# A change to a kernel

A Trainium2 kernel in Tile. Each change is traced through the code before it is run; then its result is given, and at the end why.

## The inputs

From the reference program:

~~~python
kernel_name = 'mk_adaln_ffn_d2_seqx_r4_fc2c5a'
~~~

The reference program's inputs, by name, type and shape:

~~~text
x: float32 [128, 64, 256]
cond_1024: float32 [128, 256]
L0_cond_W: float32 [256, 512]
L0_cond_b: float32 [256]
L0_cond_alpha: float32 [256]
L0_ffn_clip_x: float32 [1]
L0_ffn_clip_down: float32 [1]
L0_ffn_w_gate: float32 [704, 256]
L0_ffn_w_up: float32 [704, 256]
L0_ffn_w_down: float32 [256, 704]
L1_cond_w_q: float32 [256, 256]
L1_cond_b_q: float32 [256]
L1_cond_w_k: float32 [256, 256]
L1_cond_b_k: float32 [256]
L1_cond_w_v: float32 [256, 256]
L1_cond_b_v: float32 [256]
L1_cond_w_o: float32 [256, 256]
L1_cond_b_o: float32 [256]
L1_cond_w_f1: float32 [256, 1024]
L1_cond_b_f1: float32 [1024]
L1_cond_w_f2: float32 [1024, 256]
L1_cond_b_f2: float32 [256]
L1_cond_w_ada: float32 [256, 1536]
L1_cond_b_ada: float32 [1536]
L1_ffn_weight: float32 [256, 256]
L1_ffn_bias: float32 [256]
~~~

## The kernel

This version passes the check below. Parts that the changes do not touch are left out, as marked.

~~~python
import math
from contextlib import ExitStack, nullcontext
import numpy as np
import concourse.bass as bass
import concourse.tile as tile
from concourse import mybir
from concourse.masks import make_identity
from concourse._compat import with_exitstack
F32 = mybir.dt.float32
F32R = mybir.dt.float32r
BF16 = mybir.dt.bfloat16
I8 = mybir.dt.int8
F8 = mybir.dt.float8e4
AF = mybir.ActivationFunctionType
ALU = mybir.AluOpType
AX = mybir.AxisListType
PSUM = bass.MemoryType.PSUM
DRAM = bass.MemoryType.DRAM
P = 128
B, T, D = 128, 64, 256
NT = B * T
NTILE = NT // P
IF = 704
FF = 1024
H, HD = 16, 16
HV = HD + 1
QMAX = 127.0
EPS = 1e-7
EPS2 = EPS * EPS
TINY = 1e-15
ARTANH = (1.0 / 7.0, 1.0 / 5.0, 1.0 / 3.0)
TANH = (-17.0 / 315.0, 2.0 / 15.0, -1.0 / 3.0)
MAX_T = float(np.float32(1.0 - 1e-5))
R = 0.5 * math.log((1.0 + MAX_T) / (1.0 - MAX_T))
MAGIC = 12582912.0
GN = 4 * P
NG = NT // GN
AR = 8
TS = 4
CFG = {'rnd': 'S', 'ef': 8, 'fill': {'x1a': 'V', 'mod0': 'V'}, 'hold': [3, 0], 'mk': 2, 'raw': 1, 'mv': 6, 'xs': 3, 'la': 3, 'sb': 7, 'qks': 'GGGG', 'deq': 'VV', 'first': 1000, 'hb': 2, 'q_h': 'P', 'q_x1': 'P', 'q_xr': 'P', 'q_ot': 'P', 'q_out': 'P', 'q_ada': 'P', 'room': [[0.3, 0.3, 0.55], [0.5, 0.4, 0.2]], 'qv': 64, 'p1': 'GVGVGVGV', 'x1': 3, 'u1': 16, 'u2': 6, 'qkv': 2, 'sq': 1, 'uT1': 2, 'uT2': 2, 'qM': 2, 'kT': 2, 'e': 4, 'oT': 1, 'yT': 1, 'hq': 2, 'hl': 2, 'xr': 1, 'ot': 2, 'ada00': 2, 'ada02': 2, 'ada10': 2, 'ada12': 4, 'dn': 1, 'qk': 2, 'sc': 2, 'ao': 1, 'ml': 1, 'fp': 1, 'mod0': 'GGGV', 'mod1': 'VVVV', 'sqm0': 'SSSS', 'sqm1': 'SSSS', 'su0': 'VVVV', 'su1': 'VGVG', 'q8': 'GGGGGG', 'hqc': 'SSSVVV', 'qm': 'SSSS', 'x1a': 'GV', 'gate0': 'GGGG', 'gate1': 'GGGG', 'yb': 'GG', 'va': 'GGGG', 'sqt': 'SSSS', 'sqg': 'SSSS', 'sqo': 'SSVS', 'f2e': 'SSSS', 'early': 0, 'q8f': 'VVVVVV', 'hqf': 'SSSVVV', 'fl': 1, 'un': 2, 'jsu': 1, 'LA': 5, 'LM': 3, 'tl': 6, 'ord': 1, 'xt': 3, 'q_xt': 'P'}
GT = 4
NGR = NTILE // GT
LA, LM = CFG["LA"], CFG["LM"]
def _beta(a, b):
    return math.exp(math.lgamma(a) + math.lgamma(b) - math.lgamma(a + b))
RATIO = _beta(HD / 2, 0.5) / _beta(D / 2, 0.5)
def bc_in(ap, n):
    return ap.unsqueeze(2).broadcast_to((ap.shape[0], ap.shape[1], n))
def bc_out(ap, n):
    return ap.unsqueeze(1).broadcast_to((ap.shape[0], n, ap.shape[1]))
@with_exitstack
def tile_kernel(ctx, tc, a, out):
    nc = tc.nc
    V, S, G_, PE = nc.vector, nc.scalar, nc.gpsimd, nc.tensor
    dma = nc.sync.dma_start
    x_tok = a["x"].rearrange("b t d -> (b t) d").rearrange("(n p) d -> p n d", p=P)
    out_tok = out.rearrange("b t d -> (b t) d").rearrange("(n p) d -> p n d", p=P)
    const = ctx.enter_context(tc.tile_pool(name="const", bufs=1))
    dram = ctx.enter_context(tc.tile_pool(name="dram", bufs=1, space=DRAM))
    ada_d = dram.tile([B, AR, 6 * D], F32, name="ada_d")
    h_d = dram.tile([NG, 5, P, GN], F32, name="h_d")
    hr_d = dram.tile([NG // 2, P, GN], F32, name="hr_d")
    x1_d = dram.tile([P, NTILE, D], F32, name="x1_d")
    ident = const.tile([P, P], F32, name="ident")
    make_identity(nc, ident)
    def turn(dst, src):
        PE.transpose(dst, src, ident[: src.shape[0], : src.shape[0]])
    ones = const.tile([P, P], F32, name="ones")
    V.memset(ones, 1.0)
    ones3 = const.tile([P, 3, P], BF16, name="ones3")
# ... lines 71 to 73 left out
    mhead = const.tile([P, 4], F32, name="mhead")
    V.tensor_reduce(mhead, ident.rearrange("p (j v d) -> p v j d", v=4, d=HD), AX.XY, ALU.add)
    wt = ctx.enter_context(tc.tile_pool(name="wt", bufs=1))
    wqkv = wt.tile([P, 2, 2, 3 * D], F32R, name="wqkv")
    wm = wt.tile([P, 2, 2, 2 * D], F32R, name="wm")
    wo = wt.tile([P, 2, D], F32, name="wo")
    wfT = wt.tile([P, 2, D], F32, name="wfT")
    wdT = wt.tile([P, 6, D], BF16, name="wdT")
    bo = wt.tile([P, D], F32, name="bo")
    bf2 = wt.tile([P, D], F32, name="bf2")
    bb2 = wt.tile([P, 1], F32, name="bb2")
    rows3 = wt.tile([P, 2 * D], BF16, name="rows3")
    V.memset(rows3, 0.0)
    sdh = wt.tile([P, D], F32, name="sdh")
    cu = wt.tile([P, 1], F32, name="cu")
    ep = ctx.enter_context(tc.tile_pool(name="ep", bufs=1))
    def split(dst, src):
        hi, lo = dst
        S.copy(hi, src)
        G_.tensor_tensor(lo, src, hi.bitcast(F32), ALU.subtract)
    def pmax(pool, ps, dst, src):
        pt = ps.tile([P, 512], F32, name="pt", tag="pt")
        turn(pt[:1, :P], src)
        m = pool.tile([1, 1], F32, name="pmx", tag="pmx", bufs=2)
        V.tensor_reduce(m, pt[:1, :P], AX.X, ALU.max)
        pt = ps.tile([P, 512], F32, name="pt", tag="pt")
        PE.matmul(pt[:, :1], lhsT=ones[:1, :], rhs=m, start=True, stop=True)
        V.tensor_copy(dst, pt[:, :1])
    with ExitStack() as l0:
        fpool = l0.enter_context(tc.tile_pool(name="ffn0", bufs=1, side="right"))
        wgT = fpool.tile([P, 2, IF], BF16, name="wgT")
        wuT = fpool.tile([P, 2, IF], BF16, name="wuT")
        s_g = fpool.tile([P, 6], F32, name="s_g")
        s_u = fpool.tile([P, 6], F32, name="s_u")
        sd_bc = fpool.tile([P, D], F32, name="sd_bc")
        sx = fpool.tile([P, 1], F32, name="sx")
        sig = fpool.tile([P, 2], F32, name="sig")
        sgx = fpool.tile([P, 6], F32, name="sgx")
        sux = fpool.tile([P, 6], F32, name="sux")
        am = fpool.tile([P, 6, NG], F32, name="am")
        am1 = fpool.tile([P, 2], F32, name="am1")
        hs_ = l0.enter_context(ExitStack())
        hpool = hs_.enter_context(tc.tile_pool(name="hs", bufs=1, side="right"))
        with ExitStack() as sc_:
            hsT = hpool.tile([P, 2, T, B], F32, name="hsT")
            hmax = hpool.tile([P, T], F32, name="hmax")
            setup = sc_.enter_context(tc.tile_pool(name="setup", bufs=1))
            wk = sc_.enter_context(tc.tile_pool(name="scan", bufs=3))
            ps_t = sc_.enter_context(tc.tile_pool(name="ps_t", bufs=3, space=PSUM))
            ps_z = sc_.enter_context(tc.tile_pool(name="ps_z", bufs=2, space=PSUM))
            WT = setup.tile([P, 4, D], F32, name="WT")
            dma(out=WT, in_=a["c_WT"].rearrange("(k p) n -> p k n", p=P))
            h0T = setup.tile([P, 2, B], F32, name="h0T")
            dma(out=h0T, in_=a["condT"].rearrange("(c p) b -> p c b", p=P))
            alpha = setup.tile([P, 2], F32, name="alpha")
            dma(out=alpha, in_=a["c_alphaT"])
            leak = setup.tile([P, 2], F32, name="leak")
            V.tensor_scalar(leak, alpha, -1.0, 1.0, ALU.mult, ALU.add)
            xT = a["xT"].rearrange("(c p) t b -> p c (t b)", p=P)
            xts = []
            def load_x(n):
                t = wk.tile([P, 2, TS * B], F32, name="xt", tag="xt", bufs=3)
                dma(out=t, in_=xT[:, :, n * TS * B : (n + 1) * TS * B])
                xts.append(t)
            load_x(0)
            def split3(src, n_, e):
                out = []
                for i in range(3):
                    part = setup.tile([n_, src.shape[1]], BF16, name=f"s3p{i}", tag=f"s3p{n_}{src.shape[1]}{i}")
                    e.tensor_copy(part, src)
                    if i < 2:
                        e.tensor_tensor(src, src, part, ALU.subtract)
                    out.append(part)
                return out
            gate3 = setup.tile([P, D], BF16, name="gate3")
            V.memset(gate3, 0.0)
            ones4 = setup.tile([P, TS * B], BF16, name="ones4")
            V.memset(ones4, 1.0)
            def to_rows3(parts, dst):
                for i, part in enumerate(parts):
                    for n in range(part.shape[0]):
                        r = n // 2 * 32 + i
                        dma(out=dst[r : r + 1, n % 2 * D : (n % 2 + 1) * D], in_=part[n : n + 1, :])
            cb = setup.tile([1, D], F32, name="cb")
            dma(out=cb, in_=a["c_b"].partition_broadcast(1))
            to_rows3(split3(cb, 1, V), gate3)
            load_x(1)
            def mx_scale(sc, rc, src):
                V.tensor_reduce(sc, src.rearrange("p (n k) -> p n k", k=32), AX.X, ALU.max,
                                apply_absolute_value=True)
                V.tensor_scalar(sc, sc, 1.0 / 7.5, 1e-30, ALU.mult, ALU.max)
                V.reciprocal(rc, sc)
            def mx_round(q8, t):
                V.tensor_scalar(q8, t, 2.0 ** -6, 2.0 ** -27, ALU.mult, ALU.subtract, saturate=False)
            def bank():
                return ps_t.tile([P, 512], F32, name="pt", tag="pt")
            def stage(shape, src):
                t = setup.tile(shape, F32, name="st", tag="stage", bufs=3)
                dma(out=t, in_=src)
                return t
            def stage2(shape, src):
                t = setup.tile(shape, F32, name="st2", tag="stage2", bufs=2)
                dma(out=t, in_=src)
                return t
            def quant_rows(w, scale):
                V.tensor_reduce(scale, w, AX.X, ALU.max, apply_absolute_value=True)
                V.tensor_scalar(scale, scale, 1.0 / QMAX, None, ALU.mult)
                inv = setup.tile([P, 1], F32, name="winv", tag="winv", bufs=4)
                V.reciprocal(inv, scale)
                G_.tensor_scalar(w, w, inv, MAGIC, ALU.mult, ALU.add)
                G_.tensor_scalar(w, w, -MAGIC, 1.0, ALU.add, ALU.mult)
            def pieces():
                clips = setup.tile([P, 2], F32, name="clips")
# ... lines 187 to 190 left out
                for w, sc, dst in ((a["w_gate"], s_g, wgT), (a["w_up"], s_u, wuT)):
                    wn = setup.tile([P, 6, D], F32, name="wn", tag="stage", bufs=3)
# ... lines 193 to 206 left out
                sd = setup.tile([P, 2], F32, name="sd")
# ... lines 208 to 223 left out
                for c in range(2):
                    diag = setup.tile([P, P], F32, name="diag", tag="diag", bufs=2)
# ... lines 226 to 232 left out
                r4 = setup.tile([4, D], F32, name="r4")
# ... lines 234 to 243 left out
                wsc = setup.tile([P, 2, 16], F32, name="wsc")
# ... lines 245 to 249 left out
                w8 = setup.tile([P, 2 * D], F8, name="w8")
# ... lines 251 to 261 left out
            def products():
                for w in range(2):
                    st = stage2([P, 2, 3 * D], a["w_ada"].rearrange("(c p) k -> p c k", p=P)[:, :, w * 3 * D : (w + 1) * 3 * D])
                    ba = setup.tile([P, 3 * D], F32, name="ba", tag="ba", bufs=2)
# ... lines 266 to 279 left out
                b1T = setup.tile([P, 8], F32, name="b1T")
# ... lines 281 to 283 left out
                r2 = setup.tile([1, 2 * D], F32, name="r2")
                for w, s_ in ((0, s1), (1, s2)):
# ... lines 286 to 291 left out
                    gst = setup.tile([P, 2, D], F32, name="gst", tag="gst", bufs=2)
# ... lines 293 to 308 left out
                bsq = setup.tile([P, 8], F32, name="bsq")
                bs1 = setup.tile([P, 1], F32, name="bs1")
# ... lines 311 to 316 left out
            for i in range(4):
                va = ep.tile([P, H, 2, HV], F32, name=f"va{i}", tag=f"va{i}", bufs=1)
# ... lines 319 to 324 left out
            def z_first(i):
                st = slice(i * B, (i + 1) * B)
                for c in range(2):
                    for k in range(2):
                        PE.matmul(pgs[0][c][:, st], lhsT=WT[:, 2 + k, c * P : (c + 1) * P], rhs=xts[0][:, k, st],
                                  start=(i == 0 and k == 0), stop=False, skip_group_check=True)
            def z_parts(n):
                pgs[n] = [ps_z.tile([P, TS * B], F32, name=f"pg{c}", tag=f"pg{c}") for c in range(2)]
                for c in range(2):
                    sl = slice(c * P, (c + 1) * P)
                    PE.matmul(pgs[n][c], lhsT=gate3[:, sl], rhs=ones4, start=True, stop=False)
                    for k in range(2):
                        PE.matmul(pgs[n][c], lhsT=WT[:, 2 + k, sl], rhs=xts[n][:, k, :],
                                  start=False, stop=(k == 1))
                        yield
            pgs[0] = [ps_z.tile([P, TS * B], F32, name=f"pg{c}", tag=f"pg{c}") for c in range(2)]
            z_first(0)
            for n in range(T // TS):
# ... lines 343 to 347 left out
                for i in range(TS):
# ... lines 349 to 356 left out
                    if n == 0:
                        for c in range(2):
                            lp = PE.matmul(pg[c][:, st], lhsT=gate3[:, c * P : (c + 1) * P], rhs=ones4[:, :B],
                                           start=False, stop=False, skip_group_check=True)
                    for c in range(2):
                        gate = wk.tile([P, B], F32, name="gate", tag=f"gate{c}", bufs=2)
                        S.activation(gate, pg[c][:, st], AF.Sigmoid)
                        with tc.issue_after(lv.ins) if c else nullcontext():
                            V.tensor_tensor(gate, gate, z[:, c, :], ALU.mult)
                        lv = V.scalar_tensor_tensor(gate, hp[:, c, :], leak[:, c : c + 1], gate, ALU.mult, ALU.add)
# ... lines 367 to 369 left out
                    with tc.issue_after(lv.ins), tc.issue_after(ls.ins), tc.issue_after(lp.ins):
# ... lines 371 to 374 left out
                        for q in range(2):
                            if t < CFG["hold"][q]:
                                continue
                            left[q] = [min(l, 0.0) + r for l, r in zip(left[q], CFG["room"][q])]
                            while min(left[q]) > 0:
                                cost = next(todo[q], None)
                                if cost is None:
                                    break
                                left[q] = [l - c for l, c in zip(left[q], cost)]
# ... lines 384 to 388 left out
            hm = setup.tile([P, 2], F32, name="hm")
# ... lines 390 to 392 left out
            isx = hpool.tile([P, 1], F32, name="isx")
            V.reciprocal(isx, sx)
            V.tensor_scalar(sgx, s_g, sx, None, ALU.mult)
            V.tensor_scalar(sux, s_u, sx, None, ALU.mult)
        xpool = l0.enter_context(tc.tile_pool(name="xq", bufs=1))
        xqT = xpool.tile([P, 2, NT], BF16, name="xqT")
        fw = l0.enter_context(tc.tile_pool(name="fw", bufs=3))
        xp = hs_.enter_context(tc.tile_pool(name="xp", bufs=3))
        NBB = 8
        for b0 in range(0, B, NBB):
            for c in range(2):
                q8 = xp.tile([P, NBB, T], I8, name="q8", tag="q8")
                src = hsT[:, c, :, b0 : b0 + NBB].rearrange("p t b -> p b t")
                if b0 < CFG["qv"]:
                    V.tensor_scalar(q8, src, isx, None, ALU.mult)
                else:
                    G_.tensor_scalar(q8, src, isx, 0.0, ALU.mult, ALU.add)
                q8f = q8.rearrange("p b t -> p (b t)")
                dst = xqT[:, c, b0 * T : (b0 + NBB) * T]
                if c == 0:
                    V.tensor_copy(dst, q8f)
                else:
                    S.copy(dst, q8f)
        hs_.close()
        ps_a = l0.enter_context(tc.tile_pool(name="ps_a", bufs=3, space=PSUM))
        ps_t = l0.enter_context(tc.tile_pool(name="ps_t2", bufs=1, space=PSUM))
        cnt, silu = [0], []
        def h_chunk(pg, pu, j, at, dst):
            sil = fw.tile([P, GN], F32, name="sil", tag="sil")
            silu.append(S.activation(sil, pg, AF.Silu, scale=sgx[:, j : j + 1]))
            hv = fw.tile([P, GN], F32, name="hv", tag="hv", bufs=6)
            cnt[0] += 1
            if CFG["p1"][cnt[0] % 8] == "G":
                uv = fw.tile([P, GN], F32, name="uv", tag="uv")
                S.activation(uv, pu, AF.Copy, scale=sux[:, j : j + 1])
                G_.tensor_tensor(hv, uv, sil, ALU.mult)
            else:
                V.scalar_tensor_tensor(hv, pu, sux[:, j : j + 1], sil, ALU.mult, ALU.mult)
            V.tensor_reduce(am[:, j, at : at + 1], hv, AX.X, ALU.max, apply_absolute_value=True)
            dma(out=dst, in_=hv)
        V.memset(am, 0.0)
        for tb in range(NG):
            sl = slice(tb * GN, (tb + 1) * GN)
            for j in range(5):
                pg = ps_a.tile([P, GN], F32, name="pgate", tag="pgate")
                pu = ps_a.tile([P, GN], F32, name="pup", tag="pup")
                for ps, w in ((pg, wgT), (pu, wuT)):
                    for c in range(2):
                        PE.matmul(ps, lhsT=w[:, c, j * P : (j + 1) * P], rhs=xqT[:, c, sl],
                                  start=(c == 0), stop=(c == 1))
                h_chunk(pg, pu, j, tb, h_d[tb, j])
            if tb % 2:
                pg = ps_a.tile([P, GN], F32, name="pgate", tag="pgate")
                pu = ps_a.tile([P, GN], F32, name="pup", tag="pup")
                for ps, w in ((pg, wgT), (pu, wuT)):
                    for c in range(2):
                        for q in range(2):
                            s2 = slice((tb - 1 + q) * GN, (tb + q) * GN)
                            PE.matmul(ps[q * 64 : (q + 1) * 64], lhsT=w[:, c, 640:IF], rhs=xqT[:, c, s2],
                                      start=(c == 0), stop=(c == 1))
                h_chunk(pg, pu, 5, tb, hr_d[tb // 2])
        V.tensor_reduce(am1[:, 0:1], am, AX.XY, ALU.max)
        pmax(fpool, ps_t, am1[:, 1:2], am1[:, 0:1])
        sh = fpool.tile([P, 1], F32, name="sh")
        V.tensor_scalar(sh[:, 0:1], am1[:, 1:2], sig[:, 1:2], 1.0 / QMAX, ALU.mult, ALU.mult)
        V.reciprocal(cu, sh[:, 0:1])
        V.tensor_scalar(sdh, sd_bc, sh[:, 0:1], None, ALU.mult)
    fused(ctx, tc, a, out_tok, x_tok, locals())
def fused(ctx, tc, a, out_tok, x_tok, L):
    nc = tc.nc
    V, S, G_, PE = nc.vector, nc.scalar, nc.gpsimd, nc.tensor
    dma = nc.sync.dma_start
    with tc.issue_after(L["silu"][-1].ins):
        S.preload_act_table_set("natural_log_exp_and_others")
    wqkv, wm, wo, wfT, wdT = (L[k] for k in ("wqkv", "wm", "wo", "wfT", "wdT"))
    bo, bf2, bb2, rows3, sdh, cu = (L[k] for k in ("bo", "bf2", "bb2", "rows3", "sdh", "cu"))
    ones, ones3, mhead, turn = (L[k] for k in ("ones", "ones3", "mhead", "turn"))
    ada_d, h_d, hr_d, x1_d = (L[k] for k in ("ada_d", "h_d", "hr_d", "x1_d"))
    mx_scale, mx_round, ep, vas = (L[k] for k in ("mx_scale", "mx_round", "ep", "vas"))
    pl = ctx.enter_context(tc.tile_pool(name="fp", bufs=2))
    ps = ctx.enter_context(tc.tile_pool(name="fps", bufs=1, space=PSUM))
    one = ones[:, 0:1]
    len_pow = 4 * GT
    nhalf = ep.tile([P, len_pow], F32, name="nhalf", tag="nhalf", bufs=1)
    G_.memset(nhalf, -0.5)
    PASSES = ((0, 0), (1, 0), (0, 1))
    ENG = {"V": V, "G": G_, "S": S}
    Q = {"P": nc.sync, "S": S, "G": G_}
    def move(key, out, in_):
        Q[CFG["q_" + key]].dma_start(out=out, in_=in_)
    at = [0]
    def mk(name, n=2 * GT, bufs=CFG["mk"]):
        return pl.tile([P, n], F32, name=name, tag=name, bufs=bufs)
    class Pairs:
        def __init__(self, tag):
            self.t = [big(tag, [P, 2, D]) for _ in range(GT // 2)]
        def __getitem__(self, g):
            return self.t[g // 2][:, g % 2, :]
    def pick(key, g):
        es = CFG[key]
        if at[0] < CFG["ef"]:
            es = CFG["fill"].get(key, es)
        return es[g % len(es)]
    def bank(tag):
        return ps.tile([P, 512], F32, name=tag, tag=tag, bufs=CFG[tag])
    def big(tag, shape, dt=F32):
        return pl.tile(shape, dt, name=tag, tag=tag, bufs=CFG[tag])
    def square_sum(e, tag, src, acc):
        junk = pl.tile([P, D], BF16, name="junk", tag=f"junk{tag}{e}", bufs=1)
        if e == "S":
            S.activation(junk, src, AF.Square, accum_out=acc)
        else:
            V.scalar_tensor_tensor(junk, src, 1.0, src, ALU.mult, ALU.mult, accum_out=acc)
    def scale(e, dst, src, by):
        if e == "S":
            S.activation(dst, src, AF.Copy, scale=by)
        elif e == "V":
            V.tensor_scalar(dst, src, by, None, ALU.mult)
        else:
            G_.tensor_scalar(dst, src, by, 0.0, ALU.mult, ALU.add)
    def series(p, z, cs):
        V.scalar_tensor_tensor(p, z, cs[1] / cs[0], z, ALU.add, ALU.mult)
        V.scalar_tensor_tensor(p, p, cs[2] / cs[0], z, ALU.add, ALU.mult)
    def first(f):
        def g(*args, **kw):
            if not CFG["first"]:
                return f(*args, **kw)
            with tc.high_priority(offset=CFG["first"]):
                return f(*args, **kw)
        return g
    def rsqrt(dst, src, tag):
        if src.shape[1] <= len_pow:
            G_.tensor_tensor(dst, src, nhalf[:, : src.shape[1]], ALU.pow)
            return
        t = pl.tile(list(src.shape), F32, name="rs", tag=f"rs{tag}", bufs=1)
        S.activation(dst, src, AF.Ln)
        S.activation(dst, dst, AF.Exp, scale=-0.5)
        V.tensor_tensor(t, dst, dst, ALU.mult)
        V.scalar_tensor_tensor(t, t, -0.5, src, ALU.mult, ALU.mult)
        V.scalar_tensor_tensor(dst, t, 1.5, dst, ALU.add, ALU.mult)
    @first
    def radial(src, tag, scale=R, top=1.0, plus=None):
        q, t = mk(f"{tag}q", src.shape[1]), mk(f"{tag}r", src.shape[1])
        G_.tensor_scalar(q, src, 0.0 if plus is None else plus, EPS2, ALU.add, ALU.max)
        rsqrt(t, q, tag)
        G_.tensor_scalar(t, t, scale, top, ALU.mult, ALU.min)
        return t
    @first
    def ln_coeffs(mv, xs=None):
        k = lambda name, bufs=1: mk(f"{name}ln", bufs=bufs)
        m, v = mv[:, :, 0], mv[:, :, 1]
        x2s, aa = k("x2s", CFG["xs"]), k("lna", CFG["la"])
        t, rn, n_, l1, l2, z, p, far = (k(i) for i in ("t", "rn", "n", "l1", "l2", "z", "p", "far"))
# ... lines 546 to 560 left out
        S.activation(l1, n_, AF.Ln, bias=one, scale=1.0)
        S.activation(l2, n_, AF.Ln, bias=one, scale=-1.0)
# ... lines 563 to 575 left out
    def stats(mv, xs, tag):
        bn = pl.tile([P, 6], F32, name="bn", tag=f"bn{tag}", bufs=2)
        V.bn_stats(bn, xs)
        V.bn_aggr(mv, bn)
    def load_ada(which, kind, n_, i):
        t = big(f"ada{which}{kind}", [P, n_, D])
        o = (3 * which + kind) * D
        rows = ada_d[2 * i : 2 * i + 2, :, o : o + n_ * D].rearrange("s r d -> (s r) d")
        move("ada", out=t, in_=rows.unsqueeze(1).broadcast_to((2 * AR, T // AR, n_ * D)))
        return t
    def modulate(src, nm, aa, which, i0, u, un):
        for g in range(GT):
            ss = load_ada(which, 0, 2, i0 + g)
            ug = u[g]
            if pick(f"mod{which}", g) == "G":
                G_.tensor_scalar(ug, src[g], nm[:, g : g + 1], aa[:, g : g + 1], ALU.add, ALU.mult)
                G_.tensor_tensor(ug, ug, ss[:, 1, :], ALU.mult)
                G_.tensor_tensor(ug, ug, ss[:, 0, :], ALU.add)
            else:
                V.scalar_tensor_tensor(ug, src[g], nm[:, g : g + 1], ss[:, 1, :], ALU.add, ALU.mult)
                V.scalar_tensor_tensor(ug, ug, aa[:, g : g + 1], ss[:, 0, :], ALU.mult, ALU.add)
            square_sum(pick(f"sqm{which}", g), f"u{which}", ug, un[:, g : g + 1])
    def clip_ball(u, su, which):
        for g in range(GT):
            scale(pick(f"su{which}", g), u[g], u[g], su[:, g : g + 1])
    def tail_sums(av, gb, sums, g, which, tag):
        aa2, ga2, _ = sums
        square_sum(pick("sqt", g), f"t{tag}", av, aa2[:, g : g + 1])
        ENG[pick(f"gate{which}", g)].tensor_tensor(av, av, gb, ALU.mult)
        square_sum(pick("sqg", g), f"t{tag}", av, ga2[:, g : g + 1])
    def x_dot(xs, av, sums, g, tag):
        junk = pl.tile([P, D], BF16, name="junk", tag=f"junkx{tag}", bufs=1)
        V.tensor_tensor_reduce(out=junk, in0=xs, in1=av, scale=1.0, scalar=0.0,
                               op0=ALU.mult, op1=ALU.add, accum_out=sums[2][:, g : g + 1])
    @first
    def tail_coeffs(ag2, xg, x2s, xs, own, src, cols):
        k = lambda name: mk(f"{name}tc")
        gt = 2 * GT
# ... lines 614 to 622 left out
        S.activation(e, n_, AF.Exp, scale=-2.0)
# ... lines 624 to 653 left out
        return s_, r
    def combine(dst, w, av, r, g):
        V.scalar_tensor_tensor(dst, av, r[:, g : g + 1], w, ALU.mult, ALU.add)
    def two(p):
        return p.rearrange("p (i d) -> p i d", i=2)
    hls = []
    def load_h(pr):
        if pr >= NTILE // 2:
            return
        hl = ep.tile([P, 6, 2 * P], F32, name="hl", tag="hl", bufs=CFG["hl"])
        r = slice(pr // 2 % 2 * 64, pr // 2 % 2 * 64 + 64)
        ts = slice(pr % 2 * 2 * P, (pr % 2 + 1) * 2 * P)
        move("h", out=hl[:, 0:5, :], in_=h_d[pr // 2, :, :, ts].rearrange("j p t -> p j t"))
        move("h", out=hl[r, 5, :], in_=hr_d[pr // 4, r, ts])
        hls.append(hl)
    def runs(key, half):
        es, j = CFG[key], 0
        while j < 5:
            k = j + 1
            while k < 5 and es[k] == es[j]:
                k += 1
            yield es[j], slice(0, P), slice(j, k)
            j = k
        yield es[5], half, slice(5, 6)
    pairs = range(GT // 2)
    HA, HM = slice(0, GT), slice(GT, 2 * GT)
    mvs, x1s, us, uas, ums, tails = {}, {}, {}, {}, {}, {}
    def get_mv(k):
        if k not in mvs:
            mvs[k] = mk("mv", 4 * GT, CFG["mv"]).rearrange("p (g k) -> p g k", k=2)
            if k < 0 or k + LA >= NGR:
                G_.memset(mvs[k], 1.0)
        return mvs[k]
    def get_tail(k):
        if k not in tails:
            t = tails[k] = mk("ag2", 4 * GT, CFG["tl"]), mk("xg", bufs=CFG["tl"]), mk("x2n", bufs=CFG["tl"])
            if not LM <= k < NGR:
                for v in t:
                    G_.memset(v, 1.0)
        return tails[k]
    def sums(k, h):
        ag2, xg, _ = get_tail(k)
        return ag2[:, h], ag2[:, 2 * GT + h.start : 2 * GT + h.stop], xg[:, h]
    def front(i):
        i0 = at[0] = i * GT
        x1 = x1s[i] = Pairs("x1")
        mv1 = get_mv(i - LA)[:, HA, :]
        for h2 in pairs:
            pr = i0 // 2 + h2
            early = pr < CFG["early"]
            grp = pr // 2
            hs_ = slice((grp % 2) * 64, (grp % 2) * 64 + 64)
            hl = hls.pop(0)
            hq = big("hq", [P, 6, 2 * P], BF16)
            q8 = big("hb", [P, 6, 2 * P], I8)
            for e, r, j in runs("q8f" if early else "q8", hs_):
                scale(e, q8[r, j, :], hl[r, j, :], cu[r])
            for e, r, j in runs("hqf" if early else "hqc", hs_):
                if e == "V":
                    V.tensor_copy(hq[r, j, :], q8[r, j, :])
                else:
                    S.copy(hq[r, j, :], q8[r, j, :])
            load_h(pr + CFG["hl"])
            xr = big("xr", [P, 2, D])
            move("xr", out=xr, in_=x_tok[:, i0 + 2 * h2 : i0 + 2 * h2 + 2, :])
            py = bank("dn")
            for i, j in [(i, j) for i in range(2) for j in range(5)] + [(0, 5), (1, 5)]:
                r = slice(0, P) if j < 5 else hs_
                PE.matmul(py[:, i * D : (i + 1) * D], lhsT=hq[r, j, i * P : (i + 1) * P], rhs=wdT[r, j, :],
                          start=(i == 0 and j == 0), stop=(j == 5), skip_group_check=True)
            V.tensor_tensor(x1.t[h2], two(py), bc_out(sdh, 2), ALU.mult)
            ENG[pick("x1a", h2)].tensor_tensor(x1.t[h2], x1.t[h2], xr, ALU.add)
            for g in (2 * h2, 2 * h2 + 1):
                stats(mv1[:, g, :], x1[g], 1)
            move("x1", out=x1_d[:, i0 + 2 * h2 : i0 + 2 * h2 + 2, :], in_=x1.t[h2])
    def attention(i, u, sums):
        i0 = at[0] = i * GT
        oall = u
        tn = mk("tn", GT)
        for h2 in pairs:
            qkv = big("qkv", [P, 2, 3 * D])
            nh = mk("nh", 102, 2)
            uT = big("uT1", [P, 2, 2, 2 * P], F32R)
            pt = bank("qk")
            for c in range(2):
                po = pt[:, c * 256 : (c + 1) * 256].rearrange("p (s g t) -> p s g t", s=2, g=2)
                for i in range(2):
                    turn(po[:, :, i, :], u[2 * h2 + i][:, c * P : (c + 1) * P])
            ptv = two(pt)
            S.copy(uT[:, 0], ptv)
            V.tensor_tensor(uT[:, 1], ptv, uT[:, 0].bitcast(F32), ALU.subtract)
            for xy in range(2):
                cs = slice(xy * P, (xy + 1) * P)
                for lo, hi in ((0, 512), (512, 768)):
                    pm = bank("qk")
                    n_ = hi - lo
                    PE.matmul(pm[:, :n_], lhsT=ones3[:, lo // 512, :], rhs=rows3[:, :n_], start=True, stop=False)
                    for k in range(2):
                        for q, (w, z) in enumerate(PASSES):
                            PE.matmul(pm[:, :n_], lhsT=uT[:, z, k, cs], rhs=wqkv[:, w, k, lo:hi],
                                      start=False, stop=(k == 1 and q == 2))
                    S.copy(qkv[:, xy, lo:hi], pm[:, :n_])
                sq = big("sq", [P, 3 * D])
                S.activation(sq, qkv[:, xy, :], AF.Square)
                V.tensor_reduce(nh[:, xy * 48 : (xy + 1) * 48], sq.rearrange("p (h d) -> p h d", d=HD),
                                AX.X, ALU.add)
            hp = ExitStack()
# ... lines 761 to 777 left out
                ENG[pick("qks", g)].tensor_tensor(qk, qk, bc_in(comb[:, xy * 48 : xy * 48 + 32], HD), ALU.mult)
# ... lines 779 to 781 left out
                    ENG[pick("va", g)].tensor_tensor(
                        va[r, :, s, 0:HD], qkv[r, xy, 512:768].rearrange("p (h d) -> p h d", d=HD),
                        bc_in(comb[r, xy * 48 + 32 : xy * 48 + 48], HD), ALU.mult)
# ... lines 785 to 794 left out
            E = []
# ... lines 796 to 820 left out
            rden = pl.tile([P, H, 2], F32, name="rden", tag="rden", bufs=2)
# ... lines 822 to 830 left out
        for h2 in pairs:
# ... lines 832 to 851 left out
    def mlp(i, u, x2, sums):
        i0 = at[0] = i * GT
        fn2 = mk("fn2", GT)
        for h2 in pairs:
# ... lines 856 to 863 left out
            for i in range(2):
                g = 2 * h2 + i
                pm = bank("ml")
                PE.matmul(pm, lhsT=ones3[:, 2, :], rhs=rows3, start=True, stop=False)
                for k in range(2):
                    cs = slice(k * P, 2 * D)
                    for q, (w, z) in enumerate(PASSES):
                        PE.matmul(pm[:, cs], lhsT=uT[:, z, k, i * P : (i + 1) * P], rhs=wm[:, w, k, cs],
                                  start=False, stop=(k == 1 and q == 2))
                junk3 = pl.tile([P, D], BF16, name="junk3", tag="junkz", bufs=1)
                V.tensor_tensor_reduce(out=junk3, in0=pm[:, :D], in1=u[g], scale=1.0, scalar=0.0,
                                       op0=ALU.mult, op1=ALU.add, accum_out=fn2[:, g : g + 1])
                if pick("f2e", g) == "S":
                    S.copy(u[g], pm[:, D:])
                else:
                    V.tensor_copy(u[g], pm[:, D:])
        cf = radial(fn2, "cf", plus=bb2)
        av = u
        for g in range(GT):
            V.scalar_tensor_tensor(av[g], u[g], cf[:, g : g + 1], bf2,
                                   ALU.mult, ALU.add)
            gb = load_ada(1, 2, 1, i0 + g)
            tail_sums(av[g], gb[:, 0, :], sums, g, 1, "m")
            x_dot(x2[g], av[g], sums, g, "m")
        return av
    def fp6(i, av, s2):
        i0 = at[0] = i * GT
        sab = mk("sab", GT)
        S.activation(sab, s2, AF.Abs)
        for h2 in pairs:
            y = av.t[h2].rearrange("p g d -> p (g d)")
            yb = y.rearrange("p (n k) -> p n k", k=32)
            msc, mrc = mk("msc", 16), mk("mrc", 16)
            V.tensor_reduce(msc, yb, AX.X, ALU.max, apply_absolute_value=True)
            of = lambda v: v.rearrange("p (i n) -> p i n", i=2)
            hh = slice(2 * h2, 2 * h2 + 2)
            V.scalar_tensor_tensor(of(msc), of(msc), 1.0 / 7.5, bc_in(sab[:, hh], 8), ALU.mult, ALU.mult)
            V.tensor_scalar(msc, msc, 1e-30, None, ALU.max)
            V.reciprocal(mrc, msc)
            V.tensor_tensor(of(mrc), of(mrc), bc_in(s2[:, hh], 8), ALU.mult)
            ENG[pick("yb", h2)].tensor_tensor(yb, yb, bc_in(mrc, 32), ALU.mult)
            y8 = pl.tile([P, 2 * D], F8, name="y8", tag="y8", bufs=2)
            if pick("rnd", h2) == "S":
                S.activation(y8, y, AF.Copy, bias=-(2.0 ** -27), scale=2.0 ** -6, saturate=False)
            else:
                mx_round(y8, y)
            ENG[pick("deq", h2)].tensor_tensor(yb, y8.rearrange("p (n k) -> p n k", k=32), bc_in(msc, 32), ALU.mult)
            pt = bank("fp")
            for i in range(2):
                for c in range(2):
                    o = (2 * i + c) * P
                    turn(pt[:, o : o + P], y[:, o : o + P])
            yT = big("yT", [P, 4, P])
            S.copy(yT.rearrange("p c t -> p (c t)"), pt)
            pm = bank("fp")
            for i in range(2):
                o = pm[:, i * D : (i + 1) * D]
                PE.matmul(o, lhsT=ones3[:, 1, :], rhs=rows3[:, D:], start=True, stop=False)
                for c in range(2):
                    PE.matmul(o, lhsT=yT[:, 2 * i + c, :], rhs=wfT[:, c, :], start=False, stop=(c == 1))
            ot = big("ot", [P, 2, D])
            move("ot", out=ot, in_=x1_d[:, i0 + 2 * h2 : i0 + 2 * h2 + 2, :])
            V.tensor_tensor(ot, two(pm), ot, ALU.add)
            move("out", out=out_tok[:, i0 + 2 * h2 : i0 + 2 * h2 + 2, :], in_=ot)
    def norms(k, xs):
        on_a, on_m = k + LA < NGR, k >= 0
        mv = mvs.pop(k)
        un, nm = mk("un"), mk("nm")
        if not (on_a and on_m):
            G_.memset(un, 1.0)
        x2n, la = ln_coeffs(mv, xs)
        V.tensor_scalar(nm, mv[:, :, 0], -1.0, None, ALU.mult)
        todo = []
        if on_m:
            um = ums[k] = Pairs("u2")
            todo.append((1, k, us[k], um, HM))
        if on_a:
            ua = uas[k + LA] = Pairs("u1")
            todo.append((0, k + LA, x1s[k + LA], ua, HA))
        for which, i, x, u, h in todo:
            at[0] = i * GT
            modulate(x, nm[:, h], la[:, h], which, i * GT, u, un[:, h])
            if not CFG["jsu"]:
                clip_ball(u, radial(un[:, h], f"su{which}"), which)
        if CFG["jsu"]:
            su = radial(un, "su")
            for which, i, x, u, h in todo:
                clip_ball(u, su[:, h], which)
        if on_a:
            G_.tensor_copy(get_tail(k + LA)[2][:, HA], x2n[:, HA])
        if on_m:
            G_.tensor_copy(get_tail(k + LM)[2][:, HM], x2n[:, HM])
    def tail(k):
        on_a, on_m = k < NGR, k >= LM
        own = None
        if on_a:
            own = mk("xss", bufs=CFG["sb"])
            G_.memset(own, 1.0)
            x1 = Pairs("xt")
            for h2 in pairs:
                move("xt", out=x1.t[h2], in_=x1_d[:, GT * k + 2 * h2 : GT * k + 2 * h2 + 2, :])
            for g in range(GT):
                x_dot(x1[g], uas[k][g], sums(k, HA), g, "a")
        ag2, xg, x2n = tails.pop(k)
        s_, r = tail_coeffs(ag2, xg, x2n, xss.pop(k - LM, None), own, HA, HM)
        if on_a:
            u, mv = uas.pop(k), get_mv(k)
            for g in range(GT):
                combine(u[g], x1[g], u[g], r[:, HA], g)
                stats(mv[:, HM, :][:, g, :], u[g], 2)
            us[k] = u
            xss[k] = own
        if on_m:
            u, x2 = ums.pop(k - LM), us.pop(k - LM)
            for g in range(GT):
                combine(u[g], x2[g], u[g], r[:, HM], g)
            return u, s_[:, HM]
    xss = {}
    for pr in range(CFG["hl"]):
        load_h(pr)
    for i in range(CFG["fl"]):
        front(i)
    for k in range(-LA, NGR + LM):
        done = tail(k) if k >= 0 else None
        if done and CFG["ord"] == 0:
            fp6(k - LM, *done)
        if k < NGR:
            norms(k, xss.get(k))
        if done and CFG["ord"] == 1:
            fp6(k - LM, *done)
        if 0 <= k < NGR:
            mlp(k, ums[k], us[k], sums(k + LM, HM))
        if k + LA < NGR:
            attention(k + LA, uas[k + LA], sums(k + LA, HA))
        if done and CFG["ord"] == 2:
            fp6(k - LM, *done)
        if k + LA + CFG["fl"] < NGR:
            front(k + LA + CFG["fl"])
_INS = {
    "c_b": "L0_cond_b",
# ... lines 1004 to 1009 left out
_OUTS = [((B, T, D), "float32")]
def layouts(inputs):
    g = {k: np.ascontiguousarray(inputs[v]) for k, v in _INS.items()}
    tr = lambda v, *axes: np.ascontiguousarray(np.transpose(np.asarray(v), axes))
    g["xT"] = tr(inputs["x"], 2, 1, 0)
    g["condT"] = tr(inputs["cond_1024"], 1, 0)
    g["c_WT"] = tr(inputs["L0_cond_W"], 1, 0)
    g["c_alphaT"] = tr(np.reshape(inputs["L0_cond_alpha"], (2, P)), 1, 0)
    g["w_f1T"] = tr(inputs["L1_cond_w_f1"], 1, 0)
    g["b_f1T"] = tr(np.reshape(inputs["L1_cond_b_f1"], (8, P)), 1, 0)
    return g
def kernel(**inputs):
    import concourse.bacc as _bacc
# ... lines 1023 to 1027 left out
    for name, arr in layouts(inputs).items():
        arrays[f"in_{name}_dram"] = arr
        aps[name] = nc.dram_tensor(
# ... lines 1031 to 1033 left out
    for i, (shape, dtype) in enumerate(_OUTS):
        dt = _mybir.dt.from_np(np.dtype(dtype))
        outs.append(nc.dram_tensor(f"out_{i}_dram", shape, dt, kind="ExternalOutput").ap())
# ... lines 1037 to 1041 left out
~~~

## The check

Each version is built for the chip and then run in the instruction-level simulator with its race detector on. The run must end, and the outputs must be finite and agree with the reference within bounds. A version can fail by a data race, a semaphore race, a deadlock, NaN or inf, wrong values, a read of memory that it has not written, or a refusal by the build. The simulator fills memory that was never written with NaN and refuses most reads of bytes that still belong to an earlier tile. Tile gives a tile its slot at its first write; tiles of one tag take their slots in the order in which the code first writes them, while other ready work may be reordered; a deadlock over slots is found when the kernel is built. The race detector takes semaphore waits and drains, with what follows from them, as order. Queue order serves between TensorE's matmuls and transposes, except in the row-tile case below; on another engine it does not order a compute instruction's write after an earlier compute instruction's read, whatever the distance. It also counts as data races, when nothing orders them, two engines on one PSUM bank and 32-partition quadrant, reads included; two matmuls from different row tiles of one tiling mode into one bank and quadrant; and two Pool instructions in which different Q7 cores both read or both write the same 16 partitions, the cores being counted from each operand's start partition. A wait on an engine's compute instruction covers its earlier compute instructions. Most reads of SBUF or PSUM bytes last written under another tensor's name are refused, padding included.

## Change 1, to the kernel above

~~~diff
--- before.py
+++ after.py
@@ -36,8 +36,9 @@
 GN = 4 * P
 NG = NT // GN
 AR = 8
+NK = 2
 TS = 4
-CFG = {'rnd': 'S', 'ef': 8, 'fill': {'x1a': 'V', 'mod0': 'V'}, 'hold': [3, 0], 'mk': 2, 'raw': 1, 'mv': 6, 'xs': 3, 'la': 3, 'sb': 7, 'qks': 'GGGG', 'deq': 'VV', 'first': 1000, 'hb': 2, 'q_h': 'P', 'q_x1': 'P', 'q_xr': 'P', 'q_ot': 'P', 'q_out': 'P', 'q_ada': 'P', 'room': [[0.3, 0.3, 0.55], [0.5, 0.4, 0.2]], 'qv': 64, 'p1': 'GVGVGVGV', 'x1': 3, 'u1': 16, 'u2': 6, 'qkv': 2, 'sq': 1, 'uT1': 2, 'uT2': 2, 'qM': 2, 'kT': 2, 'e': 4, 'oT': 1, 'yT': 1, 'hq': 2, 'hl': 2, 'xr': 1, 'ot': 2, 'ada00': 2, 'ada02': 2, 'ada10': 2, 'ada12': 4, 'dn': 1, 'qk': 2, 'sc': 2, 'ao': 1, 'ml': 1, 'fp': 1, 'mod0': 'GGGV', 'mod1': 'VVVV', 'sqm0': 'SSSS', 'sqm1': 'SSSS', 'su0': 'VVVV', 'su1': 'VGVG', 'q8': 'GGGGGG', 'hqc': 'SSSVVV', 'qm': 'SSSS', 'x1a': 'GV', 'gate0': 'GGGG', 'gate1': 'GGGG', 'yb': 'GG', 'va': 'GGGG', 'sqt': 'SSSS', 'sqg': 'SSSS', 'sqo': 'SSVS', 'f2e': 'SSSS', 'early': 0, 'q8f': 'VVVVVV', 'hqf': 'SSSVVV', 'fl': 1, 'un': 2, 'jsu': 1, 'LA': 5, 'LM': 3, 'tl': 6, 'ord': 1, 'xt': 3, 'q_xt': 'P'}
+CFG = {'rnd': 'S', 'ef': 8, 'fill': {'x1a': 'V', 'mod0': 'V'}, 'hold': [3, 0], 'mk': 2, 'raw': 1, 'mv': 6, 'xs': 3, 'la': 3, 'sb': 7, 'qks': 'GGGG', 'deq': 'VV', 'first': 1000, 'hb': 2, 'q_h': 'P', 'q_x1': 'P', 'q_xr': 'P', 'q_ot': 'P', 'q_out': 'P', 'q_ada': 'P', 'room': [[0.3, 0.3, 0.55], [0.5, 0.4, 0.2]], 'qv': 64, 'p1': 'GVGVGVGV', 'x1': 3, 'u1': 12, 'u2': 3, 'qkv': 1, 'sq': 1, 'uT1': 2, 'uT2': 2, 'qM': 2, 'kT': 2, 'e': 4, 'oT': 1, 'yT': 1, 'hq': 2, 'hl': 2, 'xr': 1, 'ot': 2, 'ada00': 2, 'ada02': 2, 'ada10': 2, 'ada12': 4, 'dn': 1, 'qk': 2, 'sc': 2, 'ao': 1, 'ml': 1, 'fp': 1, 'mod0': 'GGGV', 'mod1': 'VVVV', 'sqm0': 'SSSS', 'sqm1': 'SSSS', 'su0': 'VVVV', 'su1': 'VGVG', 'q8': 'GGGGGG', 'hqc': 'SSSVVV', 'qm': 'SSSS', 'x1a': 'GV', 'gate0': 'GGGG', 'gate1': 'GGGG', 'yb': 'GG', 'va': 'GGGG', 'sqt': 'SSSS', 'sqg': 'SSSS', 'sqo': 'SSVS', 'f2e': 'SSSS', 'early': 0, 'q8f': 'VVVVVV', 'hqf': 'SSSVVV', 'fl': 1, 'un': 2, 'jsu': 1, 'LA': 5, 'LM': 3, 'tl': 6, 'ord': 1, 'xt': 3, 'q_xt': 'P'}
 GT = 4
 NGR = NTILE // GT
 LA, LM = CFG["LA"], CFG["LM"]
@@ -100,7 +101,7 @@
         PE.matmul(pt[:, :1], lhsT=ones[:1, :], rhs=m, start=True, stop=True)
         V.tensor_copy(dst, pt[:, :1])
     with ExitStack() as l0:
-        fpool = l0.enter_context(tc.tile_pool(name="ffn0", bufs=1, side="right"))
+        fpool = l0.enter_context(tc.tile_pool(name="ffn0", bufs=1))
         wgT = fpool.tile([P, 2, IF], BF16, name="wgT")
         wuT = fpool.tile([P, 2, IF], BF16, name="wuT")
         s_g = fpool.tile([P, 6], F32, name="s_g")
@@ -399,11 +400,12 @@
         fw = l0.enter_context(tc.tile_pool(name="fw", bufs=3))
         xp = hs_.enter_context(tc.tile_pool(name="xp", bufs=3))
         NBB = 8
-        for b0 in range(0, B, NBB):
+        order = [*range(NK, NG), *range(NK)]
+        for at, b0 in enumerate(NBB * n for n in order):
             for c in range(2):
                 q8 = xp.tile([P, NBB, T], I8, name="q8", tag="q8")
                 src = hsT[:, c, :, b0 : b0 + NBB].rearrange("p t b -> p b t")
-                if b0 < CFG["qv"]:
+                if at * NBB < CFG["qv"]:
                     V.tensor_scalar(q8, src, isx, None, ALU.mult)
                 else:
                     G_.tensor_scalar(q8, src, isx, 0.0, ALU.mult, ALU.add)
@@ -414,13 +416,19 @@
                 else:
                     S.copy(dst, q8f)
         hs_.close()
+        kept = ExitStack()
+        keep = kept.enter_context(tc.tile_pool(name="keep", bufs=1, side="right"))
+        hk = [keep.tile([P, 5, GN], F32, name=f"hk{i}") for i in range(NK)]
+        hkr = [keep.tile([P, 1, GN], F32, name=f"hkr{i}") for i in range(NK // 2)]
         ps_a = l0.enter_context(tc.tile_pool(name="ps_a", bufs=3, space=PSUM))
         ps_t = l0.enter_context(tc.tile_pool(name="ps_t2", bufs=1, space=PSUM))
         cnt, silu = [0], []
-        def h_chunk(pg, pu, j, at, dst):
+        def h_chunk(pg, pu, j, at, dst, hv=None):
             sil = fw.tile([P, GN], F32, name="sil", tag="sil")
             silu.append(S.activation(sil, pg, AF.Silu, scale=sgx[:, j : j + 1]))
-            hv = fw.tile([P, GN], F32, name="hv", tag="hv", bufs=6)
+            stays = hv is not None
+            if not stays:
+                hv = fw.tile([P, GN], F32, name="hv", tag="hv", bufs=6)
             cnt[0] += 1
             if CFG["p1"][cnt[0] % 8] == "G":
                 uv = fw.tile([P, GN], F32, name="uv", tag="uv")
@@ -429,9 +437,10 @@
             else:
                 V.scalar_tensor_tensor(hv, pu, sux[:, j : j + 1], sil, ALU.mult, ALU.mult)
             V.tensor_reduce(am[:, j, at : at + 1], hv, AX.X, ALU.max, apply_absolute_value=True)
-            dma(out=dst, in_=hv)
+            if not stays:
+                dma(out=dst, in_=hv)
         V.memset(am, 0.0)
-        for tb in range(NG):
+        for tb in order:
             sl = slice(tb * GN, (tb + 1) * GN)
             for j in range(5):
                 pg = ps_a.tile([P, GN], F32, name="pgate", tag="pgate")
@@ -440,7 +449,7 @@
                     for c in range(2):
                         PE.matmul(ps, lhsT=w[:, c, j * P : (j + 1) * P], rhs=xqT[:, c, sl],
                                   start=(c == 0), stop=(c == 1))
-                h_chunk(pg, pu, j, tb, h_d[tb, j])
+                h_chunk(pg, pu, j, tb, h_d[tb, j], hk[tb][:, j, :] if tb < NK else None)
             if tb % 2:
                 pg = ps_a.tile([P, GN], F32, name="pgate", tag="pgate")
                 pu = ps_a.tile([P, GN], F32, name="pup", tag="pup")
@@ -450,7 +459,7 @@
                             s2 = slice((tb - 1 + q) * GN, (tb + q) * GN)
                             PE.matmul(ps[q * 64 : (q + 1) * 64], lhsT=w[:, c, 640:IF], rhs=xqT[:, c, s2],
                                       start=(c == 0), stop=(c == 1))
-                h_chunk(pg, pu, 5, tb, hr_d[tb // 2])
+                h_chunk(pg, pu, 5, tb, hr_d[tb // 2], hkr[tb // 2][:, 0, :] if tb < NK else None)
         V.tensor_reduce(am1[:, 0:1], am, AX.XY, ALU.max)
         pmax(fpool, ps_t, am1[:, 1:2], am1[:, 0:1])
         sh = fpool.tile([P, 1], F32, name="sh")
@@ -469,7 +478,9 @@
     ones, ones3, mhead, turn = (L[k] for k in ("ones", "ones3", "mhead", "turn"))
     ada_d, h_d, hr_d, x1_d = (L[k] for k in ("ada_d", "h_d", "hr_d", "x1_d"))
     mx_scale, mx_round, ep, vas = (L[k] for k in ("mx_scale", "mx_round", "ep", "vas"))
+    hk, hkr, kept = (L[k] for k in ("hk", "hkr", "kept"))
     pl = ctx.enter_context(tc.tile_pool(name="fp", bufs=2))
+    late = {"pool": None, "tags": {"u2", "uT2", "yT", "ot", "ada10", "ada12", "xt"}}
     ps = ctx.enter_context(tc.tile_pool(name="fps", bufs=1, space=PSUM))
     one = ones[:, 0:1]
     len_pow = 4 * GT
@@ -496,9 +507,9 @@
     def bank(tag):
         return ps.tile([P, 512], F32, name=tag, tag=tag, bufs=CFG[tag])
     def big(tag, shape, dt=F32):
-        return pl.tile(shape, dt, name=tag, tag=tag, bufs=CFG[tag])
+        return (late["pool"] if tag in late["tags"] else pl).tile(shape, dt, name=tag, tag=tag, bufs=CFG[tag])
     def square_sum(e, tag, src, acc):
-        junk = pl.tile([P, D], BF16, name="junk", tag=f"junk{tag}{e}", bufs=1)
+        junk = pl.tile([P, D], BF16, name="junk", tag=f"junk{e}", bufs=1)
         if e == "S":
             S.activation(junk, src, AF.Square, accum_out=acc)
         else:
@@ -703,17 +714,21 @@
             early = pr < CFG["early"]
             grp = pr // 2
             hs_ = slice((grp % 2) * 64, (grp % 2) * 64 + 64)
-            hl = hls.pop(0)
+            ts = slice(h2 * 2 * P, (h2 + 1) * 2 * P)
+            hl = hls.pop(0) if i >= NK else None
             hq = big("hq", [P, 6, 2 * P], BF16)
             q8 = big("hb", [P, 6, 2 * P], I8)
             for e, r, j in runs("q8f" if early else "q8", hs_):
-                scale(e, q8[r, j, :], hl[r, j, :], cu[r])
+                src = hl[r, j, :] if i >= NK else (hkr[i // 2] if j.start == 5 else hk[i])[r, :, ts][
+                    :, slice(0, 1) if j.start == 5 else j, :]
+                scale(e, q8[r, j, :], src, cu[r])
             for e, r, j in runs("hqf" if early else "hqc", hs_):
                 if e == "V":
                     V.tensor_copy(hq[r, j, :], q8[r, j, :])
                 else:
                     S.copy(hq[r, j, :], q8[r, j, :])
-            load_h(pr + CFG["hl"])
+            if i >= NK:
+                load_h(pr + CFG["hl"])
             xr = big("xr", [P, 2, D])
             move("xr", out=xr, in_=x_tok[:, i0 + 2 * h2 : i0 + 2 * h2 + 2, :])
             py = bank("dn")
@@ -902,7 +917,7 @@
             V.reciprocal(mrc, msc)
             V.tensor_tensor(of(mrc), of(mrc), bc_in(s2[:, hh], 8), ALU.mult)
             ENG[pick("yb", h2)].tensor_tensor(yb, yb, bc_in(mrc, 32), ALU.mult)
-            y8 = pl.tile([P, 2 * D], F8, name="y8", tag="y8", bufs=2)
+            y8 = late["pool"].tile([P, 2 * D], F8, name="y8", tag="y8", bufs=2)
             if pick("rnd", h2) == "S":
                 S.activation(y8, y, AF.Copy, bias=-(2.0 ** -27), scale=2.0 ** -6, saturate=False)
             else:
@@ -980,10 +995,13 @@
             return u, s_[:, HM]
     xss = {}
     for pr in range(CFG["hl"]):
-        load_h(pr)
+        load_h(2 * NK + pr)
     for i in range(CFG["fl"]):
         front(i)
     for k in range(-LA, NGR + LM):
+        if k == 0:
+            kept.close()
+            late["pool"] = ctx.enter_context(tc.tile_pool(name="late", bufs=2))
         done = tail(k) if k >= 0 else None
         if done and CFG["ord"] == 0:
             fp6(k - LM, *done)
~~~

### Trace

1. The diff, hunk by hunk.
- Constants: `NK = 2`; slots of tag `u1` go 16→12, `u2` 6→3, `qkv` 2→1.
- Pool `ffn0` moves from the right side to the default side.
- The `xqT` loop runs in `order` = 2..15, 0, 1; the engine choice uses `at * NBB`.
- New right-side pool `keep`: `hk0`, `hk1` [128,5,512] and `hkr0` [128,1,512], fp32. `h_chunk` takes `hv` and skips the DMA when it is given.
- The FFN loop follows `order`; blocks 0 and 1 write `hk[tb][:, j, :]` and `hkr[0]`.
- `fused`: seven tags and `y8` go to pool `late`; the junk tag becomes `junk{e}`.
- `front`: new `ts`; `hls.pop`, `src` and `load_h` now depend on `i >= NK`.
- The first loads are pairs 4 and 5; at `k == 0` `keep` closes and `late` opens.

2. Reordered producer loops. `b0 = 8n` writes `xqT` columns 512n..512n+511, which block `tb = n` reads. Chunk 5 at `tb = 1` reads blocks 0 and 1, both written by the quantise loop. `am` is memset and indexed by `tb`, and a max does not depend on order. `h_d[0]`, `h_d[1]` and `hr_d[0]` are now never written. `load_h` is called only with `pr >= 4`, so it reads `h_d[2..]` and `hr_d[1..]` alone. `hkr0` is chunk 88, `p1[88 % 8] = 'G'`: GpSimd reads `uv` and `sil` and writes `hkr0`, all in SBUF, which is legal.

3. Space and pool use. `keep` is 2×10240 + 2048 = 22528 bytes per partition and opens after the 64 KiB `hsT` pool closes. In `fused` the slot cuts save 4×2048 + 3×2048 + 6144 = 20480 bytes, and the `late` tags leave `fp` while `keep` lives. Is a `late` tag requested while the pool is `None`? `u2` and `ada10` need `on_m` (`k >= 0`); `xt` is in `tail`; `ada12`, `yT`, `ot` and `y8` are in `mlp` and `fp6`. All these calls follow the opening at `k == 0`. The `uT2` request is in a part left out.

4. Do the slot cuts deadlock? `uas[j]` is written in `norms(j-5)` and freed by `combine` in `tail(j+3)`. Twelve slots hold six groups, so `norms(1)` (group 6) needs `tail(3)`. With three `u2` slots, the second tile of `ums[1]` needs `fp6(0)`, which also follows `tail(3)`. `tail(3)` reads sums from `attention(3)` and `mlp(0)` and `x2n` from `norms(-2)` and `norms(0)`, all written before `norms(1)`. In general `norms(k)` needs `tail(k+2)` and `fp6(k-1)`. Of their printed tags, `xt`, `xss`, `*tc`, `junkxa`, `sab`, `msc`, `fp`, `yT` and `ot` are not shared with `norms(k)`, `mlp(k)` or `front` in the printed lines. `junkS` is shared by `norms`, `mlp` and `attention`, but the squares that `tail(k+2)` needs precede `norms(k)` in code. Ready work can be reordered, so the printed lines form no cycle. The readers of `qkv` and of the banks of `mlp` and `attention`, and `tail_coeffs`, are partly left out.

5. `front(0)`, `h2 = 0`. Here `i = 0`, `pr = 0`, `hs_ = 0:64`, `ts = 0:256`. `runs("q8")` yields chunks 0:5 on all partitions and chunk 5:6 on `hs_`. The sources are `hk[0][:, 0:5, 0:256]` and `hkr[0][0:64, 0:1, 0:256]`, which match `q8[r, j, :]` in shape and what `load_h(0)` used to fetch. They are ordered after their writers, also through `cu`, which follows the max over every chunk.

6. Does `i` keep its value for `h2 = 1`? The same body holds `for i, j in [(i, j) for i in range(2) for j in range(5)] + [(0, 5), (1, 5)]:`. This rebinds `i` in the scope of `front`, and the last pair leaves `i = 1`. Before the change nothing read `i` after that loop, since `i0` was fixed at the top. Now `i >= NK`, `hk[i]` and `hkr[i // 2]` read it. So on every `h2 = 1` trip `i` is 1: no pop, no `load_h`, and the source is `hk[1]`.

7. The fronts by hand, with `hls = [4, 5]` at the start.
- `front(0)`, `h2 = 1`: reads `hk[1]` where `hk[0]` is due, so tokens 256..511 get the activations of tokens 768..1023. The values are finite and wrong.
- `front(1)`: correct on both trips.
- `front(2)`: `h2 = 0` pops pair 4 (correct) and loads pair 6; `h2 = 1` reads `hk[1]`.
- `front(3)`: `pr = 6` pops pair 5 and loads 8.
- `front(4)`: `pr = 8` pops pair 6 and loads 10.
- `front(5)` pops 8; from there `front(i)` pops pair 2i−2, one group behind. `front(15)` pops 28.
`hls` starts with two tiles and every pop but the last is followed by one load, so `hls` never runs empty while the code is traced.

8. Which partitions of chunk 5 hold data? `load_h` writes only `hl[r, 5, :]` with `r` starting at `pr // 2 % 2 * 64`.
- `front(3)` has `grp = 3`, `hs_ = 64:128`. The tile of pair 5 wrote 0:64, so `scale(e, q8[r, j, :], src, cu[r])` reads `hl[64:128, 5, :]`, which this tile never wrote. It is the first tile in the second `hl` slot.
- `front(4)` has `hs_ = 0:64`. The tile of pair 6 wrote 64:128. With `hl` at 2 slots it took the slot freed by pair 4, whose load wrote 0:64. The read takes bytes that still belong to the earlier tile, which the simulator refuses.
- `front(5)` and every later front are again on the opposite half.
`front(3)` and `front(4)` are issued at `k = -3` and `k = -2`. They need only `cu`, their loads and `x1` slots freed by `norms(-3)` and earlier, so no slot shortage of step 4 stands before them.

9. Reads after the close. `front(6)` is issued at `k = 0`, after `kept.close()`, and its `h2 = 1` trip reads `hk[1]` and `hkr[0]`; so do the fronts up to 15. The bytes of `keep` are then free for `late`. The Trainium skill does not say how the builder treats a tile of a closed pool. In a run this is one more read of other tokens' activations, later than those of step 8.

10. Removed instructions. The stores of `hv` for blocks 0 and 1 carried only the order to `load_h(0..3)`, which are gone too. The merged junk tag adds write-after-write order on ScalarE and has no reader.

11. Weighing. The rebinding of `i` is certain on every schedule. Its first effect, in `front(0)`, is wrong finite values, which show only at the final comparison. The reads of the unwritten half of `hl` in `front(3)` and of the earlier tile's half in `front(4)` come during the run, well before any output, and should stop it. A build refusal or a build-time deadlock from the reads of the closed `keep` pool, or from the cut slots through lines left out, is possible and would come earlier, but the printed lines do not establish it. The forecast is a refused read of unwritten or stale `hl` memory.

Verdict before the run: it reads memory that it has not written, or goes out of bounds (chance of passing: 1 in 100).

### Result

The version read memory that it had not written, or went out of bounds.

~~~text
RuntimeError: Attempt to read data for sbuf tensor hl_3001 (id: 490) accessed memory that's uninitialized
~~~

## Trying a fix

Steps 6 to 8 found this fault. The uninitialized `hl_3001` matches the unwritten half of chunk 5 in step 8. The `py` loop rebinds `i`; a repair must keep the group number for `h2 = 1`. Renaming that loop's variable cures all three readers at once.

~~~diff
--- before.py
+++ after.py
@@ -733,8 +733,8 @@
             move("xr", out=xr, in_=x_tok[:, i0 + 2 * h2 : i0 + 2 * h2 + 2, :])
             py = bank("dn")
-            for i, j in [(i, j) for i in range(2) for j in range(5)] + [(0, 5), (1, 5)]:
+            for s, j in [(s, j) for s in range(2) for j in range(5)] + [(0, 5), (1, 5)]:
                 r = slice(0, P) if j < 5 else hs_
-                PE.matmul(py[:, i * D : (i + 1) * D], lhsT=hq[r, j, i * P : (i + 1) * P], rhs=wdT[r, j, :],
-                          start=(i == 0 and j == 0), stop=(j == 5), skip_group_check=True)
+                PE.matmul(py[:, s * D : (s + 1) * D], lhsT=hq[r, j, s * P : (s + 1) * P], rhs=wdT[r, j, :],
+                          start=(s == 0 and j == 0), stop=(j == 5), skip_group_check=True)
             V.tensor_tensor(x1.t[h2], two(py), bc_out(sdh, 2), ALU.mult)
             ENG[pick("x1a", h2)].tensor_tensor(x1.t[h2], x1.t[h2], xr, ALU.add)
~~~

`front(0)` and `front(1)` now read only `hk` and `hkr`, before `kept.close()`; from `front(2)` each trip pops its own pair, starting at 4, and loads `pr + 2`. The matmuls are unchanged and the patch adds no tile. The remaining risk is what the first fault hid later in the run, left-out lines included. The printed dependencies show no cycle, so a pass is likely. Chance of passing: 82 in 100.

The patched version passed the check.

The run confirms that renaming the `py` loop's variable cures the fault; the patched version was not run on a chip. The renaming adds no order and gives up no part of the change. The cut slots, the merged junk tag and pool `late` passed with it; no run tested them alone. The forecast's "each trip pops its own pair, starting at 4, and loads `pr + 2`" fails in `front(15)`: `load_h` returns at 32 and 33.

## Why change 1 failed

The rule comes from Python's scoping: a `for` loop inside a function rebinds the function's parameter when it uses the same name, and the last value stays for the next trip of an outer loop. Before the change, `i0` was fixed first and no line after the matmul loop used what it left in `i`.

The code settles that a chip would be harmed (the failing version was not run on one): stale bytes and other tokens' activations would feed the `wdT` matmuls.

The trace in hindsight. Step 6 decided it, and steps 7 and 8 followed the value to the half of `hl` that no load had written. Step 7 overstates `front(0)`: with `i = 1`, `hkr[i // 2]` is still `hkr[0]`, so on `h2 = 1` chunk 5 is right and only chunks 0 to 4 come from the wrong tokens. Step 8 is also slightly off on the `x1` slots: the second tile of `front(4)` takes the slot of the first tile of `front(3)`, which `norms(-2)` frees. That call still precedes `front(4)` in the code, and the `hl` reads on the `h2 = 0` trips do not wait for it.

The failing run already showed that the build refused neither the reads of the closed `keep` pool nor the slots `u1` 12, `u2` 3 and `qkv` 1, the doubts of steps 4, 9 and 11. The patched version ran to its end with those slots. Steps 3 (`uT2`) and 4 (readers of `qkv`, banks) rested partly on left-out lines, and the pass bears them out. The stale read that step 8 found in `front(4)` is likely not what the message reports, since it says uninitialized.

To carry over. When a change adds uses of a function's parameter or another local name inside a loop body, check whether an inner loop rebinds that name, then run the second trip with the rebound value and compare each popped prefetch tile's written partitions with those read.
